# A change to a kernel

A Trainium2 kernel in Tile for eight cores. Each change is traced through the code before it is run; then its result is given, and at the end why.

## The inputs

From the reference program:

~~~python
kernel_name = 'mk_adj_preln_d4_adj_r2_86c03c'
~~~

The reference program's inputs, by name, type and shape, before any split over the cores:

~~~text
x: bfloat16 [4096, 64]
adj: bfloat16 [4096, 4096]
L0_gnn_t: bfloat16 [1]
L1_gnn_weight: bfloat16 [64, 64]
L2_gnn_W: bfloat16 [64, 64]
L2_gnn_b: bfloat16 [64]
L3_gnn_W_gat: bfloat16 [64, 64]
L3_gnn_a_gat: bfloat16 [128, 1]
L3_gnn_w_ih_e: bfloat16 [192, 128]
L3_gnn_w_hh_e: bfloat16 [192, 64]
L3_gnn_b_ih_e: bfloat16 [192]
L3_gnn_b_hh_e: bfloat16 [192]
L3_gnn_w_ih_n: bfloat16 [192, 64]
L3_gnn_w_hh_n: bfloat16 [192, 64]
L3_gnn_b_ih_n: bfloat16 [192]
L3_gnn_b_hh_n: bfloat16 [192]
~~~

## The kernel

This version passes the check below.

~~~python
import concourse.bass as bass
from concourse import mybir
BF = mybir.dt.bfloat16
F32 = mybir.dt.float32
ALU = mybir.AluOpType
ACT = mybir.ActivationFunctionType
EPS = 1e-5
NEG = -9.0e15
ABSENT = 3.0e38
def input_shard_spec():
    ax = ("core_a", "core_b", "hbm")
    return {"adj": (ax, None), "x": (ax, None)}
def kernel(tc, ins, outs):
    nc = tc.nc
    V, S, G, T = nc.vector, nc.scalar, nc.gpsimd, nc.tensor
    adj, x, out = ins["adj"], ins["x"], outs[0]
    with (
        tc.sbuf_pool(name="sb", bufs=1) as sb,
        tc.psum_pool(name="ps", bufs=1) as pp,
    ):
        def bank(i, shape, dt=F32, name="pk"):
            return pp.tile(shape, dt, name=name, tag=f"bank{i}")
        h0g = sb.tile([128, 8, 256], BF, name="h0g")
        h1g = sb.tile([128, 8, 256], BF, name="h1g")
        h2g = [sb.tile([128, 8, 128], BF, name=f"h2g{i}") for i in range(2)]
        h3g = [sb.tile([128, 8, 128], BF, name=f"h3g{i}") for i in range(2)]
        og = sb.tile([128, 8, 256], BF, name="og")
        E = mybir.EngineType
        with (
            tc.collective(
                replica_groups=[list(range(8))],
                shared_outs=[t[:] for t in (h0g, h1g, *h2g, *h3g, og)],
                sems=8,
            ) as cc,
            tc.manual_schedule(engines={E.PE, E.DVE, E.Activation, E.Pool, E.SP}),
        ):
            _body(nc, tc, V, S, G, T, sb, bank, cc, ins, adj, x, out, h0g, h1g, h2g, h3g, og)
SYNC = mybir.DependencyInfo(mybir.DependencyClass.Sync, mybir.DependencyReason.DATA)
AX = mybir.AxisListType.X
EARLY = 7
ON_ACT = (0, 1, 2, 5, 12)
def _body(nc, tc, V, S, G, T, sb, bank, cc, ins, adj, x, out, h0g, h1g, h2g, h3g, og):
    lo, hi = slice(0, 64), slice(64, 128)
    x0 = sb.tile([128, 4, 64], BF, name="x0")
    nc.sync.dma_start(out=x0[:], in_=x[:, :].rearrange("(p t) f -> p t f", p=128))
    nat = [sb.tile([128, 8, 2, 512], BF, name=f"nat{i}") for i in range(2)]
    adj_v = adj[:, :].rearrange("(p m) c -> p m c", m=4)
    def load_chunk(i):
        hf, r = divmod(i, 8)
        return nc.sync.dma_start(out=nat[hf][:, r], in_=adj_v[:, 2 * hf : 2 * hf + 2, 512 * r : 512 * (r + 1)])
    w1 = sb.tile([128, 64], BF, name="w1")
    w2 = sb.tile([128, 64], BF, name="w2")
    b2 = sb.tile([128, 64], BF, name="b2")
    wg = sb.tile([128, 64], BF, name="wg")
    a12 = sb.tile([64, 2], BF, name="a12")
    wie = sb.tile([96, 2, 128], BF, name="wie")
    whe = sb.tile([96, 2, 64], BF, name="whe")
    win = sb.tile([96, 2, 64], BF, name="win")
    whn = sb.tile([96, 2, 64], BF, name="whn")
    bia = sb.tile([65, 4, 192], BF, name="bia")
    dg = sb.tile([128, 4], BF, name="dg")
    ident = sb.tile([128, 128], BF, name="ident")
    identf = sb.tile([128, 128], F32, name="identf")
    eps = sb.tile([128, 1], F32, name="eps")
    ones = sb.tile([128, 512], BF, name="ones")
    cols = sb.tile([128, 1], F32, name="cols")
    V.memset(ones[:], 1.0)
    eps100 = sb.tile([128, 1], F32, name="eps100")
    V.memset(eps[:], EPS)
    V.memset(eps100[:], 100.0 * EPS)
    V.memset(cols[:], 1.0)
    G.memset(identf[:], 1.0)
    G.affine_select(out=identf[:], in_=identf[:], compare_op=ALU.is_equal, fill=0.0, base=0, pattern=[[-1, 128]], channel_multiplier=1)
    G.tensor_copy(ident[:], identf[:])
    warm = bank(3, [128, 512], name="warm")
    for i in range(5):
        T.matmul(warm[:], lhsT=ones[:, 0:128], rhs=ones[:], start=True, stop=True)
    for c in range(EARLY):
        load_chunk(c)
    for half in (lo, hi):
        nc.sync.dma_start(out=w1[half, :], in_=ins["L1_gnn_weight"][:, :])
    pid = nc.sync.partition_id()
    xc = sb.tile([128, 4, 64], F32, name="xc")
    mu = sb.tile([128, 4], F32, name="mu")
    def rows(hf):
        return slice(2 * hf, 2 * hf + 2)
    junk = [sb.tile([128, 2, 64], F32, name=f"junk{i}") for i in range(2)]
    class Norm:
        def __init__(self, tag, hf):
            self.hf = hf
            self.junk = junk[hf]
            self.ssq = sb.tile([128, 2], F32, name="ssq" + tag)
            self.sd = sb.tile([128, 2], F32, name="sd" + tag)
            self.rstd = sb.tile([128, 2], F32, name="rstd" + tag)
        def square(self, src):
            for j in range(2):
                m = 2 * self.hf + j
                V.scalar_tensor_tensor(out=self.junk[:, j, :], in0=src[:, m, :], scalar=1.0, in1=src[:, m, :], op0=ALU.mult, op1=ALU.mult, accum_out=self.ssq[:, j : j + 1])
        def square_act(self):
            for j in range(2):
                S.activation(out=self.junk[:, j, :], in_=xc[:, 2 * self.hf + j, :], func=ACT.Square, accum_out=self.ssq[:, j : j + 1])
        def root(self):
            S.activation(out=self.sd[:], in_=self.ssq[:], func=ACT.Sqrt, bias=eps[:], scale=1.0 / 64)
        def root_tenfold(self):
            S.activation(out=self.sd[:], in_=self.ssq[:], func=ACT.Sqrt, bias=eps100[:], scale=100.0 / 64)
        def invert(self):
            V.reciprocal(self.rstd[:], self.sd[:])
        def scale(self, dst):
            self.invert()
            return V.scalar_tensor_tensor(out=dst[:, rows(self.hf), :], in0=xc[:, rows(self.hf), :], scalar=0.0, in1=self.rstd[:].unsqueeze(2).to_broadcast([128, 2, 64]), op0=ALU.max, op1=ALU.mult)
    def total(dst, src):
        V.tensor_reduce(out=dst, in_=src, axis=AX, op=ALU.add)
    def send(i, dst, src):
        inc = cc.remote_dma_broadcast_einops(dst, src, remote_sem=cc.sems[i], repeat="R p f -> S p R f")
        cc.wait_inc(cc.sems[i], inc, acquire=[dst])
    def flat(t, hf):
        return t[:, rows(hf), :].rearrange("p a b -> p (a b)")
    aT = [sb.tile([128, 8, 2, 512], BF, name=f"aT{i}") for i in range(2)]
    mP = [sb.tile([128, 8, 2, 512], BF, name=f"mP{i}") for i in range(2)]
    low = sb.tile([128, 16], F32, name="low")
    jnk = sb.tile([128, 1024], BF, name="jnk")
    ALL = range(8)
    def pick(mat, r, t):
        return mat[:, r, t // 2, bass.ds(t % 2, 256, step=2)]
    def tiles(hg, rs):
        return [(r, t, hg[:, r, 64 * t : 64 * t + 64]) for r in rs for t in range(4)]
    def pieces(hg, pc):
        return [(r, 2 * pc + t2, hg[pc][:, r, 64 * t2 : 64 * t2 + 64]) for r in ALL for t2 in range(2)]
    def product(acc, mat, hs, first, last):
        n = len(hs)
        for i, (r, t, h) in enumerate(hs):
            g = i % 2
            T.matmul(acc[64 * g : 64 * g + 64, :], lhsT=h, rhs=pick(mat, r, t), start=first and i < 2, stop=last and i >= n - 2)
    pts = {}
    def transpose(c):
        hf, r = divmod(c, 8)
        pt = pts[c] = bank(2 + c % 4, [128, 2, 2, 128], name="pt")
        src = nat[hf][:, r].bitcast(F32)
        for u in range(2):
            for j in range(2):
                T.transpose(pt[:, u, j, :], src[:, j, bass.ds(u, 128, step=2)], identf[:])
    def evacuate(c):
        hf, r = divmod(c, 8)
        dst = aT[hf][:, r].rearrange("p u c -> p (u c)")
        src = pts[c][:].rearrange("p u j c -> p (u j c)").bitcast(BF)
        if c in ON_ACT:
            return S.copy(dst, src)
        else:
            return V.tensor_scalar(out=dst, in0=src, scalar1=1.0, scalar2=3.4e38, op0=ALU.mult, op1=ALU.min, accum_out=low[:, c : c + 1])
    def lowest(c):
        hf, r = divmod(c, 8)
        V.tensor_scalar(out=jnk[:], in0=aT[hf][:, r].rearrange("p u c -> p (u c)"), scalar1=1.0, scalar2=3.4e38, op0=ALU.mult, op1=ALU.min, accum_out=low[:, c : c + 1])
    sgn = sb.tile([128, 2, 512], BF, name="sgn")
    cS = sb.tile([128, 4, 4], F32, name="cS")
    def signs(m, q):
        S.activation(out=sgn[:], in_=nat[m // 2][:, 2 * q : 2 * q + 2, m % 2, :], func=ACT.Sign, accum_out=cS[:, m, q : q + 1])
    def mask(c, n=1):
        hf, r = divmod(c, 8)
        V.tensor_scalar(out=mP[hf][:, r : r + n], in0=aT[hf][:, r : r + n], scalar1=0.0, scalar2=None, op0=ALU.is_gt)
    def centered(e, w, name):
        wc = sb.tile([128, 65], BF, name=name)
        mn = sb.tile([128, 1], F32, name=name + "m")
        V.tensor_reduce(out=mn[:], in_=w[:], axis=AX, op=ALU.add)
        e.tensor_scalar(out=mn[:], in0=mn[:], scalar1=1.0 / 64, scalar2=None, op0=ALU.mult)
        e.tensor_scalar(out=wc[:, 0:64], in0=w[:], scalar1=mn[:], scalar2=None, op0=ALU.subtract)
        e.tensor_copy(wc[:, 64:65], mn[:])
        return wc
    class Dense:
        def __init__(self, tag, hf, yps, wc, dst, z):
            self.hf, self.yps, self.wc, self.dst = hf, yps, wc, dst
            self.z = z[:, rows(hf), :]
            self.ys = sb.tile([128, 256], BF, name="ys" + tag)
            self.n = Norm(tag, hf)
        def copy(self):
            V.tensor_copy(self.ys[:], self.yps[:])
        def multiply(self):
            for j in range(2):
                T.matmul(self.z[:, j, :], lhsT=self.ys[:, 128 * j : 128 * j + 128], rhs=self.wc[:], start=True, stop=True)
        def add(self):
            sl = rows(self.hf)
            V.tensor_tensor(out=xc[:, sl, :], in0=xc[:, sl, :], in1=self.z[:, :, 0:64], op=ALU.add)
            self.n.square(xc)
        def finish(self):
            self.n.root()
            self.n.scale(self.dst)
        def means(self):
            sl = rows(self.hf)
            V.tensor_tensor(out=mu[:, sl], in0=mu[:, sl], in1=self.z[:, :, 64], op=ALU.add)
    h0 = sb.tile([128, 4, 64], BF, name="h0")
    h1 = sb.tile([128, 4, 64], BF, name="h1")
    h2 = sb.tile([128, 4, 64], BF, name="h2")
    h3 = sb.tile([128, 4, 64], BF, name="h3")
    nx = sb.tile([128, 4, 64], F32, name="nx")
    xt = sb.tile([128, 4, 64], F32, name="xt")
    re = sb.tile([128, 4, 64], F32, name="re")
    t0 = sb.tile([128, 4], F32, name="t0")
    t1 = sb.tile([128, 4], F32, name="t1")
    ns = sb.tile([128, 4], F32, name="ns")
    n0 = [Norm(f"0{hf}", hf) for hf in range(2)]
    n1 = [Norm(f"1{hf}", hf) for hf in range(2)]
    def center(dst, src, tot):
        V.scalar_tensor_tensor(out=dst, in0=tot.unsqueeze(2).to_broadcast([128, 2, 64]), scalar=1.0 / 64, in1=src, op0=ALU.mult, op1=ALU.subtract)
    def rectify(hf):
        V.tensor_scalar(out=re[:, rows(hf), :], in0=nx[:, rows(hf), :], scalar1=-1.0, scalar2=0.0, op0=ALU.mult, op1=ALU.max)
    def descend(hf):
        for m in range(2 * hf, 2 * hf + 2):
            V.scalar_tensor_tensor(out=xt[:, m, :], in0=re[:, m, :], scalar=n0[hf].rstd[:, m % 2 : m % 2 + 1], in1=nx[:, m, :], op0=ALU.mult, op1=ALU.add, accum_out=t1[:, m : m + 1])
    hd = sb.tile([128, 4, 2, 64], BF, name="hd")
    lo2, hi2 = rows(0), rows(1)
    for sl in (lo2, hi2):
        total(t0[:, sl], x0[:, sl, :])
    for sl in (lo2, hi2):
        center(nx[:, sl, :], x0[:, sl, :], t0[:, sl])
    for hf in range(2):
        n0[hf].square(nx)
        n0[hf].root_tenfold()
    rectify(0)
    n0[0].invert()
    rectify(1)
    descend(0)
    n0[1].invert()
    center(xc[:, lo2, :], xt[:, lo2, :], t1[:, lo2])
    descend(1)
    n1[0].square(xc)
    center(xc[:, hi2, :], xt[:, hi2, :], t1[:, hi2])
    n1[1].square(xc)
    transpose(0)
    evacuate(0)
    n1[0].root()
    n1[1].root()
    n1[0].scale(h1)
    last = n1[1].scale(h1)
    transpose(1)
    evacuate(1)
    send(0, h1g[:], h1[:].rearrange("p a b -> p (a b)"))
    late = [load_chunk(c) for c in range(EARLY, 16)]
    tc.add_manual_dep(late[0].ins, last.ins.name, SYNC, reason="the all-gather of h1 goes ahead of the rest of adj")
    for half in (lo, hi):
        nc.sync.dma_start(out=w2[half, :], in_=ins["L2_gnn_W"][:, :])
    nc.sync.dma_start(out=b2[:], in_=ins["L2_gnn_b"][:].partition_broadcast(128))
    nc.sync.dma_start(out=wie[:], in_=ins["L3_gnn_w_ih_e"][:, :].rearrange("(g r) k -> r g k", r=96))
    with nc.allow_non_contiguous_dma(reason="diagonal"):
        base = adj[:, :].flatten()[bass.ds(pid * 512, 511 * 4097 + 1)]
        diag = bass.AP(base.tensor, base.offset, [[4 * 4097, 128], [4097, 4]], runtime_checks=base.runtime_checks)
        nc.sync.dma_start(out=dg[:], in_=diag)
    for i, n in enumerate(("b_ih_e", "b_hh_e", "b_ih_n", "b_hh_n")):
        nc.sync.dma_start(out=bia[64:65, i, :], in_=ins["L3_gnn_" + n][:].unsqueeze(0))
    for half in (lo, hi):
        nc.sync.dma_start(out=wg[half, :], in_=ins["L3_gnn_W_gat"][:, :])
    for t, n in ((whe, "w_hh_e"), (win, "w_ih_n"), (whn, "w_hh_n")):
        nc.sync.dma_start(out=t[:], in_=ins["L3_gnn_" + n][:, :].rearrange("(g r) k -> r g k", r=96))
    with nc.allow_non_contiguous_dma(reason="column vectors"):
        nc.sync.dma_start(out=a12[:], in_=ins["L3_gnn_a_gat"][:, :].rearrange("(i k) o -> k (i o)", i=2))
    y1 = [bank(hf, [128, 256], name=f"y1{hf}") for hf in range(2)]
    y0 = bank(7, [128, 256], name="y00")
    def layer0(r, hf, acc):
        product(acc, aT[hf], tiles(h0g, [r]), r == 0, r == 7)
    def layer1(r, hf):
        product(y1[hf], aT[hf], tiles(h1g, [r]), r == 0, r == 7)
    aM = sb.tile([128, 512], F32, name="aM")
    gM = sb.tile([128, 4, 192], BF, name="gM")
    cN = sb.tile([128, 4], F32, name="cN")
    h3T = sb.tile([65, 512], BF, name="h3T")
    rH = sb.tile([65, 2, 256], BF, name="rH")
    for c in (2, 3):
        transpose(c)
        evacuate(c)
    for hf in range(2):
        V.scalar_tensor_tensor(out=h0[:, rows(hf), :], in0=re[:, rows(hf), :], scalar=10.0, in1=n0[hf].rstd[:].unsqueeze(2).to_broadcast([128, 2, 64]), op0=ALU.mult, op1=ALU.mult)
    for d in range(2):
        G.tensor_copy(hd[:, :, d, :], h0[:])
    for c in (4, 5, 6):
        transpose(c)
        evacuate(c)
    pd0 = bank(6, [128, 512], BF, name="pd0")
    for m in range(4):
        T.transpose(pd0[:, 128 * m : 128 * m + 128], hd[:, m].rearrange("p d k -> p (d k)"), ident[:])
    h0T = sb.tile([128, 512], BF, name="h0T")
    S.copy(h0T[:], pd0[:])
    V.tensor_tensor(out=mu[:], in0=t0[:], in1=t1[:], op=ALU.subtract)
    V.tensor_scalar(out=mu[:], in0=mu[:], scalar1=1.0 / 64, scalar2=1.0, op0=ALU.mult, op1=ALU.add)
    w1c = centered(G, w1, "w1c")
    for t in (aM[:], gM[:], cN[:], rH[:, :, 128:192]):
        G.memset(t, 0.0)
    G.memset(h3T[64:65, :], 1.0)
    z1 = bank(6, [128, 4, 65], name="z1")
    d1 = [Dense(f"2{hf}", hf, y1[hf], w1c, h2, z1) for hf in range(2)]
    lowest(0)
    lowest(1)
    for q in range(3):
        signs(0, q)
    for r in range(7):
        layer1(r, 0)
    for c in (7, 8):
        transpose(c)
        evacuate(c)
    transpose(9)
    layer1(7, 0)
    d1[0].copy()
    evacuate(9)
    signs(0, 3)
    transpose(10)
    d1[0].multiply()
    d1[0].add()
    evacuate(10)
    transpose(11)
    d1[0].finish()
    send(1, h2g[0][:], flat(h2, 0))
    send(7, h0g[:], h0[:].rearrange("p a b -> p (a b)"))
    signs(1, 0)
    evacuate(11)
    for r in range(3):
        layer1(r, 1)
    for c in (12, 13):
        transpose(c)
        evacuate(c)
    signs(1, 1)
    signs(1, 2)
    mask(0)
    w2c = centered(G, w2, "w2c")
    bm = sb.tile([128, 1], F32, name="bm")
    bc = sb.tile([128, 64], F32, name="bc")
    V.tensor_reduce(out=bm[:], in_=b2[:], axis=AX, op=ALU.add)
    G.tensor_scalar(out=bm[:], in0=bm[:], scalar1=1.0 / 64, scalar2=None, op0=ALU.mult)
    G.tensor_scalar(out=bc[:], in0=b2[:], scalar1=bm[:], scalar2=None, op0=ALU.subtract)
    for r in (3, 4):
        layer1(r, 1)
    for c in (14, 15):
        transpose(c)
        evacuate(c)
    signs(1, 3)
    wid = sb.tile([96, 2, 2, 2, 64], BF, name="wid")
    for d in range(2):
        G.tensor_copy(wid[:, :, :, d, :], wie[:].rearrange("p g (i k) -> p g i k", i=2))
    for r in range(5, 8):
        layer1(r, 1)
    d1[1].copy()
    y2 = [bank(2 + hf, [128, 256], name=f"y2{hf}") for hf in range(2)]
    product(y2[0], aT[0], pieces(h2g, 0)[:8], True, False)
    mask(1)
    d1[1].multiply()
    d1[1].add()
    mask(2)
    d1[1].finish()
    for d in d1:
        d.means()
    send(2, h2g[1][:], flat(h2, 1))
    for m, q in ((2, 0), (2, 1), (2, 2)):
        signs(m, q)
    for i in range(2):
        G.tensor_tensor(out=rH[64:65, i, 0:128], in0=bia[64:65, 2 * i, 0:128], in1=bia[64:65, 2 * i + 1, 0:128], op=ALU.add)
        G.tensor_copy(rH[64:65, i, 128:192], bia[64:65, 2 * i, 128:192])
        G.tensor_scalar(out=rH[64:65, i, 192:256], in0=bia[64:65, 2 * i + 1, 128:192], scalar1=0.5, scalar2=None, op0=ALU.mult)
    z2 = bank(5, [128, 4, 65], name="z2")
    d2_ = [Dense(f"3{hf}", hf, y2[hf], w2c, h3, z2) for hf in range(2)]
    product(y2[0], aT[0], pieces(h2g, 0)[8:], False, False)
    product(y2[1], aT[1], pieces(h2g, 0), True, False)
    for r in range(8):
        layer0(r, 0, y0)
    V.tensor_tensor(out=xc[:], in0=xc[:], in1=bc[:].unsqueeze(1).to_broadcast([128, 4, 64]), op=ALU.add)
    lowest(2)
    lowest(5)
    y0h = sb.tile([128, 512], BF, name="y0h")
    V.tensor_tensor(out=y0h[:, 0:256], in0=y0[:], in1=h0T[:, 0:256], op=ALU.mult)
    lowest(12)
    fl = sb.tile([128, 2], F32, name="fl")
    V.tensor_reduce(out=fl[:, 0:1], in_=low[:], axis=AX, op=ALU.min)
    V.tensor_scalar(out=fl[:, 1:2], in0=fl[:, 0:1], scalar1=0.0, scalar2=None, op0=ALU.is_lt)
    dgf = sb.tile([128, 4], F32, name="dgf")
    dS = [sb.tile([128, 4], F32, name=f"dS{i}") for i in range(4)]
    d2 = sb.tile([128, 4], F32, name="d2")
    G.tensor_copy(dgf[:], dg[:])
    G.tensor_scalar(out=dS[0][:], in0=dgf[:], scalar1=0.0, scalar2=-1.0, op0=ALU.is_gt, op1=ALU.mult)
    G.tensor_scalar(out=dS[1][:], in0=dgf[:], scalar1=-1.0, scalar2=None, op0=ALU.mult)
    G.tensor_scalar(out=dS[2][:], in0=dgf[:], scalar1=0.0, scalar2=-1.0, op0=ALU.is_lt, op1=ALU.mult)
    G.tensor_scalar(out=dS[3][:], in0=dgf[:], scalar1=0.0, scalar2=-1.0, op0=ALU.min, op1=ALU.mult)
    G.tensor_scalar(out=d2[:], in0=dgf[:], scalar1=0.5, scalar2=None, op0=ALU.mult)
    dI = sb.tile([128, 4, 4, 128], BF, name="dI")
    def diag_matrix(i, e):
        for m in range(4):
            e.tensor_scalar(out=dI[:, i, m, :], in0=ident[:], scalar1=dS[i][:, m : m + 1], scalar2=None, op0=ALU.mult)
    diag_matrix(0, G)
    cnt = sb.tile([128, 4, 3], F32, name="cnt")
    cT = sb.tile([128, 4, 3], F32, name="cT")
    lim = sb.tile([128, 4, 3], F32, name="lim")
    ev3 = sb.tile([128, 4, 3], F32, name="ev3")
    def count(e):
        e.tensor_tensor(out=cT[:, :, 0], in0=cN[:], in1=dS[0][:], op=ALU.add)
        e.tensor_tensor(out=cnt[:, :, 1], in0=cN[:], in1=dS[2][:], op=ALU.add)
        e.tensor_tensor(out=cT[:, :, 1], in0=cT[:, :, 0], in1=cnt[:, :, 1], op=ALU.add)
        e.tensor_scalar(out=cT[:, :, 1], in0=cT[:, :, 1], scalar1=-1.0, scalar2=4096.0, op0=ALU.mult, op1=ALU.add)
        e.tensor_tensor(out=cT[:, :, 2], in0=cS[:, :, 0], in1=cS[:, :, 1], op=ALU.add)
        e.tensor_tensor(out=cT[:, :, 2], in0=cT[:, :, 2], in1=cS[:, :, 2], op=ALU.add)
        e.tensor_tensor(out=cT[:, :, 2], in0=cT[:, :, 2], in1=cS[:, :, 3], op=ALU.add)
        e.tensor_tensor(out=cnt[:, :, 0], in0=cT[:, :, 0], in1=cT[:, :, 2], op=ALU.add)
        e.tensor_tensor(out=cnt[:, :, 2], in0=cT[:, :, 1], in1=cT[:, :, 2], op=ALU.subtract)
        e.tensor_scalar(out=lim[:], in0=cnt[:], scalar1=0.0, scalar2=0.5, op0=ALU.is_gt, op1=ALU.subtract)
        e.tensor_scalar(out=lim[:], in0=lim[:], scalar1=ABSENT, scalar2=2.0, op0=ALU.mult, op1=ALU.mult)
        e.tensor_scalar(out=ev3[:, :, 2], in0=lim[:, :, 2], scalar1=NEG, scalar2=None, op0=ALU.min)
    rP = sb.tile([128, 194], BF, name="rP")
    wcat = sb.tile([128, 192], BF, name="wcat")
    winT = sb.tile([64, 192], BF, name="winT")
    wgT = sb.tile([64, 128], BF, name="wgT")
    pw2 = bank(6, [64, 4, 192], BF, name="pw2")
    for i, w in enumerate((win, whe, whn)):
        for g in range(2):
            T.transpose(pw2[:, i, 96 * g : 96 * g + 96], w[:, g, :], ident[0:96, 0:96])
    T.transpose(pw2[:, 3, 0:128], wg[:], ident[:])
    pw1 = bank(4, [128, 2, 192], BF, name="pw1")
    for i in range(2):
        for g in range(2):
            T.transpose(pw1[:, i, 96 * g : 96 * g + 96], wid[:, g, i].rearrange("p d k -> p (d k)"), ident[0:96, 0:96])
    S.copy(winT[:], pw2[:, 0, :])
    S.copy(wgT[:], pw2[:, 3, 0:128])
    S.copy(rP[:, 0:192], pw1[:, 0, :])
    S.copy(rH[0:64, :, 0:128], pw2[:, 1:3, 0:128])
    S.mul(rH[0:64, :, 192:256], pw2[:, 1:3, 128:192], 0.5)
    signs(2, 3)
    y0 = bank(7, [128, 256], name="y01")
    product(y2[0], aT[0], pieces(h2g, 1), False, True)
    d2_[0].copy()
    product(y2[1], aT[1], pieces(h2g, 1)[:8], False, False)
    d2_[0].multiply()
    d2_[0].add()
    product(y2[1], aT[1], pieces(h2g, 1)[8:], False, True)
    d2_[1].copy()
    layer0(0, 1, y0)
    layer0(1, 1, y0)
    d2_[1].multiply()
    d2_[0].finish()
    send(3, h3g[0][:], flat(h3, 0))
    pf = bank(0, [1, 1], name="pf")
    T.matmul(pf[:], lhsT=fl[:, 1:2], rhs=cols[:, 0:1], start=True, stop=True)
    d2_[1].add()
    mask(3)
    signs(3, 0)
    d2_[1].finish()
    for d in d2_:
        d.means()
    flag = sb.tile([1, 1], mybir.dt.int32, name="flag")
    V.tensor_copy(flag[:], pf[:])
    send(4, h3g[1][:], flat(h3, 1))
    signs(3, 1)
    mask(4, 4)
    diag_matrix(1, G)
    for r in range(2, 8):
        layer0(r, 1, y0)
    pw3 = bank(4, [128, 194], name="pw3")
    T.matmul(pw3[:, 0:192], lhsT=wgT[:], rhs=winT[:], start=True, stop=True)
    T.matmul(pw3[:, 192:194], lhsT=wgT[:], rhs=a12[:], start=True, stop=True)
    pth = bank(3, [64, 512], BF, name="pth")
    for m in range(4):
        T.transpose(pth[:, 128 * m : 128 * m + 128], h3[:, m, :], ident[:])
    S.copy(rP[:, 192:194], pw3[:, 192:194])
    S.copy(wcat[:], pw3[:, 0:192])
    signs(3, 2)
    S.copy(h3T[0:64, :], pth[:])
    signs(3, 3)
    count(G)
    mask(8, 4)
    V.tensor_tensor(out=y0h[:, 256:512], in0=y0[:], in1=h0T[:, 256:512], op=ALU.mult)
    mask(12, 4)
    tiny = sb.tile([1, 1], F32, name="tiny")
    S.activation(out=tiny[:], in_=eps[0:1, :], func=ACT.Tanh)
    xres = sb.tile([128, 4, 64], F32, name="xres")
    d2h = sb.tile([128, 4, 64], F32, name="d2h")
    V.tensor_tensor(out=d2h[:], in0=h3[:], in1=d2[:].unsqueeze(2).to_broadcast([128, 4, 64]), op=ALU.mult)
    neg = nc.values_load(flag[:], min_val=0, max_val=128)
    mX = sb.tile([128, 8, 2, 2, 512], BF, name="mX")
    with tc.If(neg > 0):
        every = pieces(h3g, 0) + pieces(h3g, 1)
        def wide(r, t):
            return mX[:, r, t // 2, :, bass.ds(t % 2, 256, step=2)]
        for m in range(4):
            V.tensor_scalar(out=mX[:, 0:4].rearrange("p a b c d -> p (a b c d)")[:, 0:4096].rearrange("p (a c) -> p a c", a=8), in0=nat[m // 2][:, :, m % 2, :], scalar1=0.0, scalar2=0.0, op0=ALU.is_lt, op1=ALU.add, accum_out=cN[:, m : m + 1])
        for i in (2, 3):
            diag_matrix(i, V)
        for hf in range(2):
            for v in range(2):
                src, dst = aT[hf][:, :, :, bass.ds(v, 256, step=2)], mX[:, :, :, hf, bass.ds(v, 256, step=2)]
                if v == 0:
                    V.tensor_scalar(out=dst, in0=src, scalar1=0.0, scalar2=None, op0=ALU.is_lt)
                else:
                    V.scalar_tensor_tensor(out=dst, in0=src, scalar=0.0, in1=mP[hf][:, :, :, bass.ds(v, 256, step=2)], op0=ALU.is_lt, op1=ALU.subtract)
        accM = bank(6, [128, 512], name="accM")
        for i, (r, t, h) in enumerate(every):
            T.matmul(accM[64:128, :], lhsT=h, rhs=wide(r, t), start=i == 0, stop=False)
        for m in range(4):
            T.matmul(accM[64:128, 128 * m : 128 * m + 128], lhsT=h3[:, m, :], rhs=dI[:, 2, m, :], start=False, stop=m == 3)
        V.tensor_copy(aM[64:128, :], accM[64:128, :])
        accQ = [bank(5 + hf, [64, 256], name=f"accQ{hf}") for hf in range(2)]
        for hf in range(2):
            odd = [e for e in every if e[1] % 2]
            for i, (r, t, h) in enumerate(odd):
                T.matmul(accQ[hf][:], lhsT=h, rhs=pick(mP[hf], r, t), start=i == 0, stop=i == len(odd) - 1)
            V.tensor_copy(aM[0:64, 256 * hf : 256 * hf + 256], accQ[hf][:])
        for hf in range(2):
            V.tensor_scalar(out=mX[:, :, :, hf, :], in0=aT[hf][:], scalar1=0.0, scalar2=None, op0=ALU.min)
        accN = bank(5, [64, 512], name="accN")
        for i, (r, t, h) in enumerate(every):
            T.matmul(accN[:], lhsT=h, rhs=wide(r, t), start=i == 0, stop=False)
        for m in range(4):
            T.matmul(accN[:, 128 * m : 128 * m + 128], lhsT=h3[:, m, :], rhs=dI[:, 3, m, :], start=False, stop=m == 3)
        ntS = sb.tile([64, 512], BF, name="ntS")
        V.tensor_copy(ntS[:], accN[:])
        for m in range(4):
            accG = bank(5 + m % 2, [128, 192], name="accG")
            T.matmul(accG[:], lhsT=ntS[:, 128 * m : 128 * m + 128], rhs=wcat[0:64, :], start=True, stop=True)
            V.tensor_copy(gM[:, m, :], accG[:])
        pw4 = bank(5, [128, 194], BF, name="pw4")
        for g in range(2):
            T.transpose(pw4[:, 96 * g : 96 * g + 96], wid[:, g, 1].rearrange("p d k -> p (d k)"), ident[0:96, 0:96])
        V.tensor_copy(rP[64:128, 0:192], pw4[64:128, 0:192])
        sw = sb.tile([128, 2], BF, name="sw")
        V.tensor_copy(sw[64:128, :], rP[64:128, 192:194])
        V.tensor_copy(rP[64:128, 192:193], sw[64:128, 1:2])
        V.tensor_copy(rP[64:128, 193:194], sw[64:128, 0:1])
        count(V)
    aP = [bank(hf, [128, 256], name=f"aP{hf}") for hf in range(2)]
    aA = [bank(2 + hf, [128, 256], name=f"aA{hf}") for hf in range(2)]
    pS = [sb.tile([128, 256], BF, name=f"pS{hf}") for hf in range(2)]
    uS = [sb.tile([128, 256], BF, name=f"uS{hf}") for hf in range(2)]
    mx = sb.tile([128, 4], F32, name="mx")
    zz = sb.tile([128, 4, 3], F32, name="zz")
    zs = sb.tile([128, 4], F32, name="zs")
    pq = sb.tile([128, 4, 2], F32, name="pq")
    pd = sb.tile([128, 2, 4, 128], BF, name="pd")
    pB = sb.tile([128, 512], F32, name="pB")
    def h3_rows(m):
        return h3T[:, 128 * m : 128 * m + 128]
    def first(acc, mat, i, hf):
        product(acc[hf], mat[hf], pieces(h3g, 0)[:8], True, False)
        for j in range(2):
            m = 2 * hf + j
            T.matmul(acc[hf][0:64, 128 * j : 128 * j + 128], lhsT=h3[:, m, :], rhs=dI[:, i, m, :], start=False, stop=False)
    def first_rest(acc, mat, hf):
        product(acc[hf], mat[hf], pieces(h3g, 0)[8:], False, False)
    def second(acc, mat, hf):
        product(acc[hf], mat[hf], pieces(h3g, 1), False, True)
    def positives(hf):
        V.tensor_tensor(out=pS[hf][:], in0=aP[hf][:], in1=aM[:, 256 * hf : 256 * hf + 256], op=ALU.add)
    def edge_gates(hf):
        for j in range(2):
            T.matmul(gE[hf][:, j, :], lhsT=h3_rows(2 * hf + j), rhs=rH[:, 0, :], start=True, stop=False)
            T.matmul(gE[hf][:, j, 0:192], lhsT=pS[hf][:, 128 * j : 128 * j + 128], rhs=rP[:, 0:192], start=False, stop=True)
    def node_gates(hf):
        for j in range(2):
            T.matmul(gN[hf][:, j, :], lhsT=h3_rows(2 * hf + j), rhs=rH[:, 1, :], start=j == 0, stop=False)
    def node_negatives(hf):
        for j in range(2):
            T.matmul(gN[hf][:, j, 0:192], lhsT=pd[:, 1, 2 * hf + j, :], rhs=gM[:, 2 * hf + j, :], start=False, stop=False)
    def node_support(hf):
        for j in range(2):
            T.matmul(gN[hf][:, j, 0:192], lhsT=uS[hf][:, 128 * j : 128 * j + 128], rhs=wcat[:], start=False, stop=j == 1)
    esb = sb.tile([128, 4, 2], F32, name="esb")
    def scores(hf):
        pe = bank(hf, [128, 2, 2], name="pe")
        for j in range(2):
            T.matmul(pe[:, j, :], lhsT=pS[hf][:, 128 * j : 128 * j + 128], rhs=rP[:, 192:194], start=True, stop=True)
        sl = rows(hf)
        e, e2 = ev3[:, sl, :], ev3[:, sl, 0:2]
        V.tensor_copy(esb[:, sl, :], pe[:])
        V.scalar_tensor_tensor(out=e2, in0=esb[:, sl, :], scalar=0.2, in1=esb[:, sl, :], op0=ALU.mult, op1=ALU.max)
        V.tensor_tensor(out=e2, in0=e2, in1=lim[:, sl, 0:2], op=ALU.min)
        V.tensor_reduce(out=mx[:, sl], in_=e, axis=AX, op=ALU.max)
        V.tensor_tensor(out=e, in0=e, in1=mx[:, sl].unsqueeze(2).to_broadcast([128, 2, 3]), op=ALU.subtract)
        S.activation(out=e, in_=e, func=ACT.Exp)
    def soften(hf):
        sl = rows(hf)
        V.tensor_tensor(out=zz[:, sl, :], in0=ev3[:, sl, :], in1=cnt[:, sl, :], op=ALU.mult)
        V.tensor_reduce(out=zs[:, sl], in_=zz[:, sl, :], axis=AX, op=ALU.add)
        V.reciprocal(zs[:, sl], zs[:, sl])
        V.tensor_tensor(out=pq[:, sl, :], in0=ev3[:, sl, 0:2], in1=zs[:, sl].unsqueeze(2).to_broadcast([128, 2, 2]), op=ALU.mult)
        V.tensor_scalar(out=pd[:, 0, 2 * hf, :], in0=ident[:], scalar1=pq[:, 2 * hf, 0:1], scalar2=None, op0=ALU.mult)
        S.activation(out=pd[:, 0, 2 * hf + 1, :], in_=ident[:], func=ACT.Copy, scale=pq[:, 2 * hf + 1, 0:1])
    def negate(hf):
        sl = rows(hf)
        V.tensor_tensor(out=pq[:, sl, 1], in0=pq[:, sl, 1], in1=pq[:, sl, 0], op=ALU.subtract)
        for m in range(2 * hf, 2 * hf + 2):
            S.activation(out=pd[:, 1, m, :], in_=ident[:], func=ACT.Copy, scale=pq[:, m, 1:2])
    def spread(hf):
        pb = bank(hf, [128, 256], name="pb")
        T.matmul(pb[:], lhsT=ones[:, 0:128], rhs=pd[:, 0, rows(hf)].rearrange("p m c -> p (m c)"), start=True, stop=True)
        S.copy(pB[:, 256 * hf : 256 * hf + 256], pb[:])
    def weigh(hf):
        V.tensor_tensor(out=uS[hf][:], in0=aA[hf][:], in1=pB[:, 256 * hf : 256 * hf + 256], op=ALU.mult)
    class Cell:
        def __init__(self, g, hf, acc, tag):
            self.g, self.sl, self.acc = g, rows(hf), acc
            self.nn, self.za, self.zb = (sb.tile([128, 2, 64], F32, name=n + tag) for n in ("nn", "za", "zb"))
            self.rz = sb.tile([128, 2, 128], F32, name="rz" + tag)
            self.tr, self.tz = self.rz[:, :, 0:64], self.rz[:, :, 64:128]
        def gates(self):
            S.activation(out=self.rz[:], in_=self.g[:, :, 0:128], func=ACT.Tanh, scale=0.5)
        def new(self):
            V.scalar_tensor_tensor(out=self.nn[:], in0=self.tr, scalar=1.0, in1=self.g[:, :, 192:256], op0=ALU.add, op1=ALU.mult)
            V.tensor_tensor(out=self.nn[:], in0=self.nn[:], in1=self.g[:, :, 128:192], op=ALU.add)
            self.update()
        def tanh(self):
            S.activation(out=self.nn[:], in_=self.nn[:], func=ACT.Tanh)
        def keep(self, e):
            e.tensor_tensor(out=self.zb[:], in0=self.tz, in1=d2h[:, self.sl, :], op=ALU.mult)
            e.tensor_tensor(out=self.zb[:], in0=self.zb[:], in1=xres[:, self.sl, :], op=ALU.add)
        def update(self):
            V.scalar_tensor_tensor(out=self.za[:], in0=self.tz, scalar=1.0, in1=d2[:, self.sl].unsqueeze(2).to_broadcast([128, 2, 64]), op0=ALU.subtract, op1=ALU.mult)
        def final(self, e):
            e.tensor_tensor(out=self.nn[:], in0=self.nn[:], in1=self.za[:], op=ALU.mult)
            e.tensor_tensor(out=self.acc, in0=self.zb[:], in1=self.nn[:], op=ALU.subtract)
    ob = sb.tile([128, 4, 64], BF, name="ob")
    gN = [bank(6 + hf, [128, 2, 256], name=f"gN{hf}") for hf in range(2)]
    ce = [Cell(None, hf, xres[:, rows(hf), :], f"e{hf}") for hf in range(2)]
    cn = [Cell(gN[hf], hf, ob[:, rows(hf), :], f"n{hf}") for hf in range(2)]
    first(aP, mP, 0, 0)
    first_rest(aP, mP, 0)
    ps0 = bank(4, [128, 4], name="ps0")
    for m in range(4):
        T.matmul(ps0[:, m : m + 1], lhsT=y0h[:, 128 * m : 128 * m + 128], rhs=ones[:, 0:1], start=True, stop=True)
    second(aP, mP, 0)
    V.tensor_scalar(out=mu[:], in0=mu[:], scalar1=bm[:], scalar2=None, op0=ALU.add)
    V.scalar_tensor_tensor(out=mu[:], in0=ps0[:], scalar=-0.01, in1=mu[:], op0=ALU.mult, op1=ALU.add)
    gE = [bank(4 + hf, [128, 2, 256], name=f"gE{hf}") for hf in range(2)]
    for hf in range(2):
        ce[hf].g = gE[hf]
    positives(0)
    first(aP, mP, 0, 1)
    first_rest(aP, mP, 1)
    scores(0)
    edge_gates(0)
    V.tensor_tensor(out=xres[:], in0=xc[:], in1=mu[:].unsqueeze(2).to_broadcast([128, 4, 64]), op=ALU.add)
    second(aP, mP, 1)
    ce[0].gates()
    positives(1)
    soften(0)
    first(aA, aT, 1, 0)
    scores(1)
    edge_gates(1)
    first_rest(aA, aT, 0)
    V.scalar_tensor_tensor(out=xres[:], in0=d2h[:], scalar=2.0, in1=xres[:], op0=ALU.mult, op1=ALU.add)
    spread(0)
    negate(0)
    ce[0].new()
    ce[0].tanh()
    ce[0].keep(G)
    ce[1].gates()
    soften(1)
    second(aA, aT, 0)
    node_gates(0)
    node_negatives(0)
    weigh(0)
    negate(1)
    ce[1].new()
    ce[1].tanh()
    ce[0].final(G)
    ce[1].keep(G)
    first(aA, aT, 1, 1)
    first_rest(aA, aT, 1)
    spread(1)
    node_support(0)
    node_gates(1)
    node_negatives(1)
    ce[1].final(G)
    cn[0].gates()
    second(aA, aT, 1)
    cn[0].new()
    cn[0].tanh()
    cn[0].keep(G)
    weigh(1)
    node_support(1)
    cn[0].final(V)
    send(5, og[:, :, 0:128], flat(ob, 0))
    cn[1].gates()
    cn[1].new()
    cn[1].tanh()
    cn[1].keep(G)
    cn[1].final(V)
    send(6, og[:, :, 128:256], flat(ob, 1))
    nc.sync.dma_start(out=out[:, :].rearrange("(r p t) f -> p r (t f)", r=8, p=128), in_=og[:])
~~~

## The check

Each version is built for the chip and then run in the instruction-level simulator with its race detector on. The run must end, and the outputs must be finite and agree with the reference within bounds. A version can fail by a data race, a semaphore race, a deadlock, NaN or inf, wrong values, a read of memory that it has not written, or a refusal by the build. The simulator fills memory that was never written with NaN and refuses most reads of bytes that still belong to an earlier tile. Tile gives a tile its slot at its first write; tiles of one tag take their slots in the order in which the code first writes them, while other ready work may be reordered; a deadlock over slots is found when the kernel is built. The race detector takes semaphore waits and drains, with what follows from them, as order. Queue order serves between TensorE's matmuls and transposes, except in the row-tile case below; on another engine it does not order a compute instruction's write after an earlier compute instruction's read, whatever the distance. It also counts as data races, when nothing orders them, two engines on one PSUM bank and 32-partition quadrant, reads included; two matmuls from different row tiles of one tiling mode into one bank and quadrant; and two Pool instructions in which different Q7 cores both read or both write the same 16 partitions, the cores being counted from each operand's start partition. A wait on an engine's compute instruction covers its earlier compute instructions. Most reads of SBUF or PSUM bytes last written under another tensor's name are refused, padding included.

## Change 1, to the kernel above

~~~diff
--- before.py
+++ after.py
@@ -105,9 +105,9 @@
             S.activation(out=self.sd[:], in_=self.ssq[:], func=ACT.Sqrt, bias=eps100[:], scale=100.0 / 64)
         def invert(self):
             V.reciprocal(self.rstd[:], self.sd[:])
-        def scale(self, dst):
+        def scale(self, dst, src=None):
             self.invert()
-            return V.scalar_tensor_tensor(out=dst[:, rows(self.hf), :], in0=xc[:, rows(self.hf), :], scalar=0.0, in1=self.rstd[:].unsqueeze(2).to_broadcast([128, 2, 64]), op0=ALU.max, op1=ALU.mult)
+            return V.scalar_tensor_tensor(out=dst[:, rows(self.hf), :], in0=xc[:, rows(self.hf), :] if src is None else src, scalar=0.0, in1=self.rstd[:].unsqueeze(2).to_broadcast([128, 2, 64]), op0=ALU.max, op1=ALU.mult)
     def total(dst, src):
         V.tensor_reduce(out=dst, in_=src, axis=AX, op=ALU.add)
     def send(i, dst, src):
@@ -173,19 +173,26 @@
             self.n = Norm(tag, hf)
         def copy(self):
             V.tensor_copy(self.ys[:], self.yps[:])
+        def residual(self):
+            for j in range(2):
+                for i in range(2):
+                    T.matmul(self.z[:, j, 0:64], lhsT=ident[:], rhs=xs[i][:, 2 * self.hf + j, :], start=i + j == 0, stop=False)
         def multiply(self):
             for j in range(2):
-                T.matmul(self.z[:, j, :], lhsT=self.ys[:, 128 * j : 128 * j + 128], rhs=self.wc[:], start=True, stop=True)
-        def add(self):
-            sl = rows(self.hf)
-            V.tensor_tensor(out=xc[:, sl, :], in0=xc[:, sl, :], in1=self.z[:, :, 0:64], op=ALU.add)
-            self.n.square(xc)
+                T.matmul(self.z[:, j, :], lhsT=self.ys[:, 128 * j : 128 * j + 128], rhs=self.wc[:], start=False, stop=j == 1)
+        def square(self):
+            for j in range(2):
+                V.scalar_tensor_tensor(out=self.n.junk[:, j, :], in0=self.z[:, j, 0:64], scalar=1.0, in1=self.z[:, j, 0:64], op0=ALU.mult, op1=ALU.mult, accum_out=self.n.ssq[:, j : j + 1])
         def finish(self):
             self.n.root()
-            self.n.scale(self.dst)
+            self.n.scale(self.dst, self.z[:, :, 0:64])
         def means(self):
             sl = rows(self.hf)
             V.tensor_tensor(out=mu[:, sl], in0=mu[:, sl], in1=self.z[:, :, 64], op=ALU.add)
+    xs = [sb.tile([128, 4, 64], BF, name=f"xs{i}") for i in range(2)]
+    def split():
+        G.tensor_copy(xs[0][:], xc[:])
+        G.tensor_tensor(out=xs[1][:], in0=xc[:], in1=xs[0][:], op=ALU.subtract)
     h0 = sb.tile([128, 4, 64], BF, name="h0")
     h1 = sb.tile([128, 4, 64], BF, name="h1")
     h2 = sb.tile([128, 4, 64], BF, name="h2")
@@ -279,6 +286,7 @@
     S.copy(h0T[:], pd0[:])
     V.tensor_tensor(out=mu[:], in0=t0[:], in1=t1[:], op=ALU.subtract)
     V.tensor_scalar(out=mu[:], in0=mu[:], scalar1=1.0 / 64, scalar2=1.0, op0=ALU.mult, op1=ALU.add)
+    split()
     w1c = centered(G, w1, "w1c")
     for t in (aM[:], gM[:], cN[:], rH[:, :, 128:192]):
         G.memset(t, 0.0)
@@ -291,26 +299,25 @@
         signs(0, q)
     for r in range(7):
         layer1(r, 0)
-    for c in (7, 8):
+    for c in (7, 8, 9):
         transpose(c)
         evacuate(c)
-    transpose(9)
+    transpose(10)
     layer1(7, 0)
     d1[0].copy()
-    evacuate(9)
+    evacuate(10)
+    for r in range(2):
+        layer1(r, 1)
     signs(0, 3)
-    transpose(10)
+    d1[0].residual()
     d1[0].multiply()
-    d1[0].add()
-    evacuate(10)
+    d1[0].square()
     transpose(11)
+    evacuate(11)
     d1[0].finish()
     send(1, h2g[0][:], flat(h2, 0))
     send(7, h0g[:], h0[:].rearrange("p a b -> p (a b)"))
     signs(1, 0)
-    evacuate(11)
-    for r in range(3):
-        layer1(r, 1)
     for c in (12, 13):
         transpose(c)
         evacuate(c)
@@ -323,7 +330,7 @@
     V.tensor_reduce(out=bm[:], in_=b2[:], axis=AX, op=ALU.add)
     G.tensor_scalar(out=bm[:], in0=bm[:], scalar1=1.0 / 64, scalar2=None, op0=ALU.mult)
     G.tensor_scalar(out=bc[:], in0=b2[:], scalar1=bm[:], scalar2=None, op0=ALU.subtract)
-    for r in (3, 4):
+    for r in (2, 3):
         layer1(r, 1)
     for c in (14, 15):
         transpose(c)
@@ -332,19 +339,22 @@
     wid = sb.tile([96, 2, 2, 2, 64], BF, name="wid")
     for d in range(2):
         G.tensor_copy(wid[:, :, :, d, :], wie[:].rearrange("p g (i k) -> p g i k", i=2))
-    for r in range(5, 8):
+    for r in range(4, 8):
         layer1(r, 1)
     d1[1].copy()
     y2 = [bank(2 + hf, [128, 256], name=f"y2{hf}") for hf in range(2)]
     product(y2[0], aT[0], pieces(h2g, 0)[:8], True, False)
+    d1[1].residual()
     mask(1)
     d1[1].multiply()
-    d1[1].add()
+    d1[1].square()
     mask(2)
     d1[1].finish()
+    send(2, h2g[1][:], flat(h2, 1))
+    V.tensor_tensor(out=xc[:], in0=z1[:, :, 0:64], in1=bc[:].unsqueeze(1).to_broadcast([128, 4, 64]), op=ALU.add)
+    split()
     for d in d1:
         d.means()
-    send(2, h2g[1][:], flat(h2, 1))
     for m, q in ((2, 0), (2, 1), (2, 2)):
         signs(m, q)
     for i in range(2):
@@ -357,7 +367,6 @@
     product(y2[1], aT[1], pieces(h2g, 0), True, False)
     for r in range(8):
         layer0(r, 0, y0)
-    V.tensor_tensor(out=xc[:], in0=xc[:], in1=bc[:].unsqueeze(1).to_broadcast([128, 4, 64]), op=ALU.add)
     lowest(2)
     lowest(5)
     y0h = sb.tile([128, 512], BF, name="y0h")
@@ -419,11 +428,13 @@
     y0 = bank(7, [128, 256], name="y01")
     product(y2[0], aT[0], pieces(h2g, 1), False, True)
     d2_[0].copy()
+    d2_[0].residual()
     product(y2[1], aT[1], pieces(h2g, 1)[:8], False, False)
     d2_[0].multiply()
-    d2_[0].add()
+    d2_[0].square()
     product(y2[1], aT[1], pieces(h2g, 1)[8:], False, True)
     d2_[1].copy()
+    d2_[1].residual()
     layer0(0, 1, y0)
     layer0(1, 1, y0)
     d2_[1].multiply()
@@ -431,31 +442,45 @@
     send(3, h3g[0][:], flat(h3, 0))
     pf = bank(0, [1, 1], name="pf")
     T.matmul(pf[:], lhsT=fl[:, 1:2], rhs=cols[:, 0:1], start=True, stop=True)
-    d2_[1].add()
+    d2_[1].square()
     mask(3)
     signs(3, 0)
+    pw3 = bank(4, [128, 194], name="pw3")
+    T.matmul(pw3[:, 0:192], lhsT=wgT[:], rhs=winT[:], start=True, stop=True)
+    T.matmul(pw3[:, 192:194], lhsT=wgT[:], rhs=a12[:], start=True, stop=True)
+    layer0(2, 1, y0)
+    layer0(3, 1, y0)
+    pth = bank(3, [64, 512], BF, name="pth")
+    def turn(hf):
+        for m in range(2 * hf, 2 * hf + 2):
+            T.transpose(pth[:, 128 * m : 128 * m + 128], h3[:, m, :], ident[:])
+        S.copy(h3T[0:64, 256 * hf : 256 * hf + 256], pth[:, 256 * hf : 256 * hf + 256])
+    turn(0)
     d2_[1].finish()
     for d in d2_:
         d.means()
     flag = sb.tile([1, 1], mybir.dt.int32, name="flag")
     V.tensor_copy(flag[:], pf[:])
     send(4, h3g[1][:], flat(h3, 1))
-    signs(3, 1)
+    V.tensor_copy(xc[:], z2[:, :, 0:64])
     mask(4, 4)
     diag_matrix(1, G)
-    for r in range(2, 8):
+    for r in range(4, 8):
         layer0(r, 1, y0)
-    pw3 = bank(4, [128, 194], name="pw3")
-    T.matmul(pw3[:, 0:192], lhsT=wgT[:], rhs=winT[:], start=True, stop=True)
-    T.matmul(pw3[:, 192:194], lhsT=wgT[:], rhs=a12[:], start=True, stop=True)
-    pth = bank(3, [64, 512], BF, name="pth")
-    for m in range(4):
-        T.transpose(pth[:, 128 * m : 128 * m + 128], h3[:, m, :], ident[:])
+    gE = [None, None]
+    gN = [None, None]
+    def gates_of_h3(g, i, hf):
+        for j in range(2):
+            T.matmul(g[:, j, :], lhsT=h3T[:, 256 * hf + 128 * j : 256 * hf + 128 * j + 128], rhs=rH[:, i, :], start=j == 0, stop=False)
     S.copy(rP[:, 192:194], pw3[:, 192:194])
     S.copy(wcat[:], pw3[:, 0:192])
-    signs(3, 2)
-    S.copy(h3T[0:64, :], pth[:])
-    signs(3, 3)
+    gE[0] = bank(4, [128, 2, 256], name="gE0")
+    gates_of_h3(gE[0], 0, 0)
+    turn(1)
+    gN[0] = bank(6, [128, 2, 256], name="gN0")
+    gates_of_h3(gN[0], 1, 0)
+    for q in (1, 2, 3):
+        signs(3, q)
     count(G)
     mask(8, 4)
     V.tensor_tensor(out=y0h[:, 256:512], in0=y0[:], in1=h0T[:, 256:512], op=ALU.mult)
@@ -482,14 +507,15 @@
                     V.tensor_scalar(out=dst, in0=src, scalar1=0.0, scalar2=None, op0=ALU.is_lt)
                 else:
                     V.scalar_tensor_tensor(out=dst, in0=src, scalar=0.0, in1=mP[hf][:, :, :, bass.ds(v, 256, step=2)], op0=ALU.is_lt, op1=ALU.subtract)
-        accM = bank(6, [128, 512], name="accM")
+        accM = bank(5, [128, 512], name="accM")
         for i, (r, t, h) in enumerate(every):
             T.matmul(accM[64:128, :], lhsT=h, rhs=wide(r, t), start=i == 0, stop=False)
         for m in range(4):
             T.matmul(accM[64:128, 128 * m : 128 * m + 128], lhsT=h3[:, m, :], rhs=dI[:, 2, m, :], start=False, stop=m == 3)
         V.tensor_copy(aM[64:128, :], accM[64:128, :])
-        accQ = [bank(5 + hf, [64, 256], name=f"accQ{hf}") for hf in range(2)]
+        accQ = [None, None]
         for hf in range(2):
+            accQ[hf] = bank(5, [64, 256], name=f"accQ{hf}")
             odd = [e for e in every if e[1] % 2]
             for i, (r, t, h) in enumerate(odd):
                 T.matmul(accQ[hf][:], lhsT=h, rhs=pick(mP[hf], r, t), start=i == 0, stop=i == len(odd) - 1)
@@ -504,7 +530,7 @@
         ntS = sb.tile([64, 512], BF, name="ntS")
         V.tensor_copy(ntS[:], accN[:])
         for m in range(4):
-            accG = bank(5 + m % 2, [128, 192], name="accG")
+            accG = bank(5, [128, 192], name="accG")
             T.matmul(accG[:], lhsT=ntS[:, 128 * m : 128 * m + 128], rhs=wcat[0:64, :], start=True, stop=True)
             V.tensor_copy(gM[:, m, :], accG[:])
         pw4 = bank(5, [128, 194], BF, name="pw4")
@@ -526,8 +552,6 @@
     pq = sb.tile([128, 4, 2], F32, name="pq")
     pd = sb.tile([128, 2, 4, 128], BF, name="pd")
     pB = sb.tile([128, 512], F32, name="pB")
-    def h3_rows(m):
-        return h3T[:, 128 * m : 128 * m + 128]
     def first(acc, mat, i, hf):
         product(acc[hf], mat[hf], pieces(h3g, 0)[:8], True, False)
         for j in range(2):
@@ -541,11 +565,7 @@
         V.tensor_tensor(out=pS[hf][:], in0=aP[hf][:], in1=aM[:, 256 * hf : 256 * hf + 256], op=ALU.add)
     def edge_gates(hf):
         for j in range(2):
-            T.matmul(gE[hf][:, j, :], lhsT=h3_rows(2 * hf + j), rhs=rH[:, 0, :], start=True, stop=False)
-            T.matmul(gE[hf][:, j, 0:192], lhsT=pS[hf][:, 128 * j : 128 * j + 128], rhs=rP[:, 0:192], start=False, stop=True)
-    def node_gates(hf):
-        for j in range(2):
-            T.matmul(gN[hf][:, j, :], lhsT=h3_rows(2 * hf + j), rhs=rH[:, 1, :], start=j == 0, stop=False)
+            T.matmul(gE[hf][:, j, 0:192], lhsT=pS[hf][:, 128 * j : 128 * j + 128], rhs=rP[:, 0:192], start=False, stop=j == 1)
     def node_negatives(hf):
         for j in range(2):
             T.matmul(gN[hf][:, j, 0:192], lhsT=pd[:, 1, 2 * hf + j, :], rhs=gM[:, 2 * hf + j, :], start=False, stop=False)
@@ -607,25 +627,21 @@
             e.tensor_tensor(out=self.nn[:], in0=self.nn[:], in1=self.za[:], op=ALU.mult)
             e.tensor_tensor(out=self.acc, in0=self.zb[:], in1=self.nn[:], op=ALU.subtract)
     ob = sb.tile([128, 4, 64], BF, name="ob")
-    gN = [bank(6 + hf, [128, 2, 256], name=f"gN{hf}") for hf in range(2)]
-    ce = [Cell(None, hf, xres[:, rows(hf), :], f"e{hf}") for hf in range(2)]
-    cn = [Cell(gN[hf], hf, ob[:, rows(hf), :], f"n{hf}") for hf in range(2)]
     first(aP, mP, 0, 0)
     first_rest(aP, mP, 0)
-    ps0 = bank(4, [128, 4], name="ps0")
-    for m in range(4):
-        T.matmul(ps0[:, m : m + 1], lhsT=y0h[:, 128 * m : 128 * m + 128], rhs=ones[:, 0:1], start=True, stop=True)
     second(aP, mP, 0)
-    V.tensor_scalar(out=mu[:], in0=mu[:], scalar1=bm[:], scalar2=None, op0=ALU.add)
-    V.scalar_tensor_tensor(out=mu[:], in0=ps0[:], scalar=-0.01, in1=mu[:], op0=ALU.mult, op1=ALU.add)
-    gE = [bank(4 + hf, [128, 2, 256], name=f"gE{hf}") for hf in range(2)]
-    for hf in range(2):
-        ce[hf].g = gE[hf]
     positives(0)
     first(aP, mP, 0, 1)
     first_rest(aP, mP, 1)
     scores(0)
+    ps0 = bank(5, [128, 4], name="ps0")
+    for m in range(4):
+        T.matmul(ps0[:, m : m + 1], lhsT=y0h[:, 128 * m : 128 * m + 128], rhs=ones[:, 0:1], start=True, stop=True)
     edge_gates(0)
+    ce = [Cell(gE[0], 0, xres[:, lo2, :], "e0"), None]
+    cn = [Cell(gN[0], 0, ob[:, lo2, :], "n0"), None]
+    V.tensor_scalar(out=mu[:], in0=mu[:], scalar1=bm[:], scalar2=None, op0=ALU.add)
+    V.scalar_tensor_tensor(out=mu[:], in0=ps0[:], scalar=-0.01, in1=mu[:], op0=ALU.mult, op1=ALU.add)
     V.tensor_tensor(out=xres[:], in0=xc[:], in1=mu[:].unsqueeze(2).to_broadcast([128, 4, 64]), op=ALU.add)
     second(aP, mP, 1)
     ce[0].gates()
@@ -633,7 +649,13 @@
     soften(0)
     first(aA, aT, 1, 0)
     scores(1)
+    gE[1] = bank(5, [128, 2, 256], name="gE1")
+    gN[1] = bank(7, [128, 2, 256], name="gN1")
+    ce[1] = Cell(gE[1], 1, xres[:, hi2, :], "e1")
+    cn[1] = Cell(gN[1], 1, ob[:, hi2, :], "n1")
+    gates_of_h3(gE[1], 0, 1)
     edge_gates(1)
+    gates_of_h3(gN[1], 1, 1)
     first_rest(aA, aT, 0)
     V.scalar_tensor_tensor(out=xres[:], in0=d2h[:], scalar=2.0, in1=xres[:], op0=ALU.mult, op1=ALU.add)
     spread(0)
@@ -644,7 +666,6 @@
     ce[1].gates()
     soften(1)
     second(aA, aT, 0)
-    node_gates(0)
     node_negatives(0)
     weigh(0)
     negate(1)
@@ -656,7 +677,6 @@
     first_rest(aA, aT, 1)
     spread(1)
     node_support(0)
-    node_gates(1)
     node_negatives(1)
     ce[1].final(G)
     cn[0].gates()
~~~

### Trace

**1. Diff by hunk.**
- `scale(dst, src=None)`: `in0` may now be something other than `xc`.
- `Dense`: `residual()` puts `xs[0]` and `xs[1]` through `ident` into `z`. `multiply` loses its start flag. `add` becomes `square`, which reads `self.z`. `finish` passes `z` to `scale`.
- New `xs` (two bf16 [128,4,64]) and `split()` on Pool.
- `split()` after `mu`; chunks 9 to 11 and `layer1(·,1)` reordered, with `d1[0].residual()` added.
- `d1[1]`: residual and square, the send of `h2` earlier, `xc = z1 + bc`, second `split()`; the old `bc` add is removed.
- `d2_`: residuals and squares. `pw3`, `pth` and `turn` move earlier, and `xc` is copied from `z2`.
- `gE[0]` (bank 4) and `gN[0]` (bank 6) open before the `If`; inside it everything uses bank 5.
- `ps0` moves to bank 5; `gE[1]` (bank 5) and `gN[1]` (bank 7) open after `scores(1)`.

**2. Does `residual` + `multiply` build the right sum in the bank?** `z1` is [128,4,65] fp32, 1040 bytes, in bank 6.
- For hf=0: (j=0,i=0) has `start=i + j == 0`, true, which clears the bits of the whole bank and writes columns 0:64. (0,1) has start false and adds. (1,0) finds clear bits and overwrites; (1,1) adds.
- `multiply` with `start=False` adds on columns 0:64 of each row and overwrites column 64, whose bit is clear.
- For hf=1 the first matmul clears the bits again, but not the data, and by then `d1[0].multiply()` has been issued on the same queue. Rows 0 and 1 keep their values for `means` and for `xc = z1 + bc`. The Trainium skill's PSUM page says `first_mm` clears bits and not data, so the sums hold.

**3. Is the residual numerically and dependency sound?** `xs[0]` is bf16(`xc`) and `xs[1]` the remainder, together about 16 bits of mantissa. `split()` comes after the last `center(xc...)`. The second one comes after `xc` is rewritten with `bc`. The tracked write-after-read on `xs` makes Pool wait for the four matmuls of `d1[1].residual()`, issued earlier. Both Pool instructions of `split` start at partition 0, so each core reads only its own 16 partitions. `bc` enters `xc` once, replacing the removed add.

**4. Are the operands of the new `square` legal?** The new line is `V.scalar_tensor_tensor(out=self.n.junk[:, j, :], in0=self.z[:, j, 0:64], scalar=1.0, in1=self.z[:, j, 0:64], ...)`. `self.z` is `z[:, rows(hf), :]`, and `z` is `z1 = bank(6, ...)` or `z2 = bank(5, ...)`, tiles of `psum_pool`. Both tensor inputs of this VectorE instruction are therefore in PSUM. The old `self.n.square(xc)` read `xc` twice, from SBUF.

The Trainium skill's PSUM page allows a VectorE instruction at most one tensor input from PSUM; with two, the chip reads the second as zeros without an error. The only exemptions are pointer scalars and the match-value pairs, and `in1` here is a [128,64] tensor stream. That both name the same bytes gives no exemption.

**5. Does the rest of the kernel ever take two PSUM inputs?** `weigh` multiplies `aA` by `pB`, which `spread` first copies from `pb` into SBUF. `scores` copies `pe` to `esb` before using `esb` twice. `y0h` uses `h0T`, an SBUF copy of `pd0`. `Cell.new` reads `g` once per instruction. In `finish`, `scale` takes `z` and the SBUF `rstd`; `xc = z1 + bc` and `means` have one PSUM input each. Only the new `square` takes two, in eight instructions (four `Dense` objects, j = 0 and 1).

**6. What would follow if it were let through with the chip's behaviour?** `in1` would be zero, so `ssq` = 0 and `sd` = sqrt(1e-5) ≈ 0.0032, giving `rstd` ≈ 316 whatever the data. `h2` would then be finite but mis-scaled, by 316 where a row's deviation is near one. So one fault has two faces: an illegal operand at the build, or wrong values after it.

**7. Chunk and layer counts.** `layer1(·,1)` now runs r = 0,1; 2,3; 4..7: eight trips, ending with r = 7 and its stop. r = 1 needs chunk 9, evacuated in the (7, 8, 9) loop; r = 3 needs chunk 11, evacuated before. `layer0(·,1)` runs 0,1, 2,3, 4..7. `signs(3,·)` has q = 0, then 1,2,3, all before `count(G)`.

**8. Slots of the moved banks.**
- Bank 4: `pw1`, `pw3`, `gE0`. The copies of `pw3` to `rP` and `wcat` are emitted before `gates_of_h3(gE[0], 0, 0)`.
- Bank 6: `pw2`'s readers precede `gN0`, and the `If` no longer names bank 6.
- Bank 5: `z2` is last read by `V.tensor_copy(xc[:], z2...)`, before `accM`; in the branch `accQ[0]` is copied out before `accQ[1]` is first written. `ps0` follows, and `mu` reads it before `gE1`.
- Bank 7: `y01` is last read into `y0h[:, 256:512]`, ahead of `gN1`.

No tile waits for a reader that stands behind its own writer.

**9. Do the gates survive their new starts?** `gates_of_h3` has `start=j == 0`: j=0 clears the bank and writes 256 columns, and j=1 overwrites on clear bits. `edge_gates` then adds on 0:192 with start false. `h3T[0:64]` is filled by `turn(0)` before the hf=0 gates and by `turn(1)` before the hf=1 ones; row 64 comes from the earlier memset, and `rH` from copies on ACT and Pool emitted before. `turn` alternates PE writes and ACT reads in bank 3, which Tile serialises within a tensor.

**10. Weighing.** Accumulation, slots and reorderings close. The two-PSUM-input `square` is unconditional, and is met while the instruction is being built. It breaks an operand rule, so a refusal by the build is the leading forecast; wrong values through a zeroed `in1` come second. A pass would need a checker that ignores the rule.

Verdict before the run: the build refuses it (chance of passing: 10 in 100).

### Result

The version was refused by the build.

~~~text
AssertionError: scalar_tensor_tensor: in0 and in1 cannot both be in PSUM; an instruction reads at most one non-scalar input from PSUM (copy one to SBUF first)
~~~

## Trying a fix

Steps 4 and 5 already found this fault: the message's `scalar_tensor_tensor`, `in0` and `in1` are the two `self.z[:, j, 0:64]` operands in `Dense.square`, both PSUM. A one-input ScalarE `Square` with `accum_out` supplies `ssq` and still reads the new sum directly from `z`.

~~~diff
--- before.py
+++ after.py
@@ -183,5 +183,5 @@
         def square(self):
             for j in range(2):
-                V.scalar_tensor_tensor(out=self.n.junk[:, j, :], in0=self.z[:, j, 0:64], scalar=1.0, in1=self.z[:, j, 0:64], op0=ALU.mult, op1=ALU.mult, accum_out=self.n.ssq[:, j : j + 1])
+                S.activation(out=self.n.junk[:, j, :], in_=self.z[:, j, 0:64], func=ACT.Square, accum_out=self.n.ssq[:, j : j + 1])
         def finish(self):
             self.n.root()
~~~

One PSUM stream per instruction removes the refusal for all four `Dense` objects, and `signs` already uses `accum_out` on ScalarE. Tile should order the new ScalarE reads against TensorE and VectorE by bank. The remaining risk is a hidden fault: `multiply` adds on 64 columns and overwrites column 64 in one matmul, and the moved banks have never run. The traced slots and sums hold, so a pass is likelier. Chance of passing: 81 in 100.

The patched version stopped with an error in the simulator.

~~~text
concourse.bass_interp.WorkerFailure: Worker process crashed during simulation: 1 (exit code 1), 2 (exit code 1), 3 (exit code 1), 4 (exit code 1), 5 (exit code 1), 6 (exit code 1), 7 (exit code 1), 8 (exit code 1)
Worker 1 raised RuntimeError: I-410: start=False matmul into z1_326 accumulates into some of its elements and overwrites others (their has_written bits differ): an earlier matmul of the group wrote a different footprint
(The other workers' errors are in this exception's `raised`, and on stderr.)
~~~

### A second try, on top of the first

The run shows the first fault gone; a second it hid now appears. In `z1_326`, `residual` writes only columns 0:64 of each row: its `start` matmul clears the bank's bits, and the four matmuls set 2 × 64 columns. `multiply` then writes 65 columns with `start=False`, so 64 find their bit set and accumulate, while column 64 finds it clear and overwrites. The narrowing in `residual` and the dropped start in `multiply` set this off; step 2 traced that mixture and took it as sound, but the simulator refuses it. A repair can give every matmul one uniform bit state. Splitting `multiply` into column 64 and columns 0:64 supplies it for `z1` and `z2` alike, and leaves `xs` alone. The gate matmuls add only on columns already set, so they need no change.

~~~diff
--- before.py
+++ after.py
@@ -180,5 +180,6 @@
         def multiply(self):
             for j in range(2):
-                T.matmul(self.z[:, j, :], lhsT=self.ys[:, 128 * j : 128 * j + 128], rhs=self.wc[:], start=False, stop=j == 1)
+                T.matmul(self.z[:, j, 64:65], lhsT=self.ys[:, 128 * j : 128 * j + 128], rhs=self.wc[:, 64:65], start=False, stop=False)
+                T.matmul(self.z[:, j, 0:64], lhsT=self.ys[:, 128 * j : 128 * j + 128], rhs=self.wc[:, 0:64], start=False, stop=j == 1)
         def square(self):
             for j in range(2):
~~~

Column 64 is now overwritten on clear bits by its own matmul, and the 64 residual columns are added to on set bits; both halves stay uniform for all four `Dense` objects, since each `residual` clears the bank first and data survives. The cost is eight more matmuls. The open risk is a fault later in the moved gate banks or the branch, which no run has reached. The recount found none, so a pass is likelier. Chance of passing: 83 in 100.

The patched version passed the check.

The pass confirms both halves: one PSUM input per squaring instruction, and one bit state per matmul into `z1` and `z2`. It is simulator evidence, as the patched version was not run on a chip. The first edit cures an operand fault. The second leaves the sums as they were, since the bits act per column, and gives up one matmul per row for two, eight more in all. A VectorE copy into `junk` before `square` was another place for the first.

## Why change 1 failed

The rule that decides the first refusal is the one that step 4 used: a VectorE instruction takes at most one tensor input from PSUM. Before the change, `add` summed `z` into `xc`, and `self.n.square(xc)` read `xc` twice from SBUF.

The second refusal rests on another rule, which the run shows: as the matmuls are written here, the simulator refuses a matmul without a start that would add to some of its elements and overwrite others. The Trainium skill's PSUM page describes the chip as deciding element by element, adding where the bit is set and overwriting where it is clear. By that page the unsplit `multiply` would have given the intended sums, so step 2's arithmetic holds and only its acceptance by the check does not. The second edit therefore removes no fault that the chip would meet: it computes the same sums and only satisfies the simulator's check. Before the change every `multiply` matmul had `start=True` over the whole row, so no mixture could arise.

The trace in hindsight. The forecast of a refusal by the build was right, and step 4 decided it. Step 5 isolated the method: four `Dense` objects with j = 0 and 1 give eight instructions, as counted. Step 3's remainder split and step 7's eight trips of `layer1(·,1)` also hold on a recount.

Step 10 counted accumulation as closed, and for the check it was not. Step 2 had described the mixture on column 64 exactly, but weighed it against the chip's rule alone; the first try's forecast named it as a risk and still expected a pass. The wrong values of step 6 were not run. The patched version keeps the bank moves, the `start=j == 0` gates and the reorderings of steps 7 to 9, so those closings agree with its pass.

To carry over. When a change makes a VectorE instruction read a PSUM accumulator in place of its SBUF copy, count the tensor inputs that now lie in PSUM; a square written as `in0` times the same `in1` counts as two. When a matmul loses its start flag, compare its columns with those that the group has already written: for matmuls written as in this kernel, the simulator wants them all set or all clear.
